# A change to a kernel

A Trainium2 kernel in raw Bass. Each change is traced through the code before it is run; then its result is given, and at the end why.

## The inputs

From the reference program:

~~~python
kernel_name = 'mk_conv_preact_d4_conv_nchw16_r2_c6fa05'
~~~

The reference program's inputs, by name, type and shape:

~~~text
x: float32 [8, 16, 112, 112]
L0_conv_w_qkv: float32 [48, 16]
L0_conv_w_proj: float32 [16, 16]
L0_conv_b_proj: float32 [16]
L0_conv_rel_pos_h: float32 [7, 1]
L0_conv_rel_pos_w: float32 [7, 1]
L1_conv_weight: float32 [16, 144]
L2_conv_W: float32 [4, 4, 48, 48, 3, 3]
L2_conv_b: float32 [4, 4, 48]
L3_conv_weight_int8: float32 [16, 16, 3, 3]
L3_conv_scale_weight: float32 [16]
L3_conv_bias: float32 [16]
~~~

## The kernel

This version passes the check below. Parts that the changes do not touch are left out, as marked.

~~~python
import numpy as np
import concourse.bass as bass
from concourse import mybir
from contextlib import ExitStack
FP32 = mybir.dt.float32
BF16 = mybir.dt.bfloat16
ALU = mybir.AluOpType
ACT = mybir.ActivationFunctionType
AX = mybir.AxisListType
B, CH, H, W = 8, 16, 112, 112
PW = 4
WPX = PW * PW
BLK = 8
BROWS = H // 4
XW = W // 2
BP = BLK * CH
WROWS = BROWS // PW
CHUNK = PW * XW
NWIN = XW // PW
SUBS = 2
SW = NWIN // SUBS
NSUB = WROWS * SUBS
G = H // 2
HG = G // 2
XP = W + 2
EPS = 1e-5
COLS, ROWS = 4, 4
RIGHT, UP, DOWN = 0, 1, 2
NQ = 4
QG = G // NQ
QX = W // NQ
QN = QG * QX
def cell_outs(col, row):
    if col == COLS - 1:
        return [RIGHT] if row == ROWS - 1 else [DOWN]
    return {0: [DOWN, RIGHT], ROWS - 1: [UP, RIGHT]}.get(row, [DOWN, UP, RIGHT])
def has_pair(col, row):
    return col > 0
def has_single(col, row):
    return col == 0 or 0 < row < ROWS - 1
CELLS = [(c, r) for c in range(COLS) for r in range(ROWS)]
LAST = (COLS - 1, ROWS - 1)
HALF_OF = {(0, 0): 1, (0, 1): 0, (0, 2): 1, (1, 0): 2, (1, 1): 0, (2, 0): 1, (2, 1): 0, (3, 0): 1, (3, 1): 0}
INPUT = ("input", 2)
def out_place(col, row, out):
    if out == RIGHT:
        return ("pair", row, 0)
    if out == UP:
        return ("pair", row - 1, 1)
    return ("half", HALF_OF[col, row]) if (col, row) in HALF_OF else ("pair", 3, 1)
def in_places(col, row):
    if col == 0:
        return [INPUT if row == 0 else out_place(0, row - 1, DOWN)]
    got = [("pair", row, 0), ("pair", row, 1)]
    return got + ([out_place(col, row - 1, DOWN)] if has_single(col, row) else [])
def single_place(col, row):
    return in_places(col, row)[-1]
def strips_of(col, row, u):
    return (u, u + 2) if has_single(col, row) else (2 * u, 2 * u + 1)
BODY = [((3, 0), 1), ((2, 2), 1), ((3, 1), 1), ((2, 3), 1), ((0, 0), 0), ((3, 2), 1), ((0, 1), 0), ((3, 3), 1),
        ((0, 2), 0), ((1, 0), 0), ((0, 3), 0), ((1, 1), 0), ((1, 2), 0), ((2, 0), 0), ((1, 3), 0), ((2, 1), 0)]
EARLY_BODY = [x for x in BODY if not x[1]]
LATE_BODY = [x for x in BODY if x[1]]
def units_of(body):
    return [(cell, o, u) for cell, late in body for o in cell_outs(*cell) for u in range(2)]
UNITS_F, UNITS, UNITS_L = units_of(EARLY_BODY), units_of(BODY), units_of(LATE_BODY)
NF, NB, NL = len(UNITS_F), len(UNITS), len(UNITS_L)
NS = NF + (B - 1) * NB + NL
def body_of(m):
    return (EARLY_BODY if m < 0 else LATE_BODY if m == B - 1 else BODY) if isinstance(m, int) else BODY
def units_in(m):
    return units_of(body_of(m))
def unit_base(m):
    return 0 if isinstance(m, int) and m < 0 else m * NB + NF
def n_dmas(key):
    return 2 if key[0] == "pair" else 6
# ... lines 77 to 79 left out
    def wrote(m, what, key):
        n[key] = n.get(key, 0) + n_dmas(key)
        need[m, what] = [(key, n[key])]
# ... lines 83 to 86 left out
        for (cell, late) in body_of(m):
# ... lines 88 to 93 left out
HALOS = count_halos()
def halo_values(m, what):
    if isinstance(m, int):
        return [(key, 16 * v) for key, v in HALOS[m, what]]
    got = []
    for (key, v), (_, v1) in zip(HALOS[0, what], HALOS[1, what]):
        for j in range(B - 2):
            assert (key, v + j * (v1 - v)) in HALOS[j, what]
        got.append((key, m * (16 * (v1 - v)) + 16 * v))
    return got
PE_FIRST = {0: [("qkv", 0, 0), ("conv1", 0, 0), ("conv1", 1, 0), ("mean2", 0, 0), ("var2", 0, 0), ("qkv", 1, 0)],
# ... lines 105 to 110 left out
PE_MID = {2: [("qkv", 1, 0)], 7: [("proj", 0, 0), ("qkv", 2, 0)], 12: [("proj", 1, 0), ("qkv", 3, 0)],
# ... lines 112 to 115 left out
PE_BEFORE = {2: [("qkv", 1, 0)], 7: [("proj", 0, 0), ("qkv", 2, 0)], 12: [("proj", 1, 0), ("qkv", 3, 0)],
# ... lines 117 to 120 left out
ACT_FIRST = {0: [("qkv", 0, 0), ("exp", 0, 0), ("qkv", 1, 0), ("exp", 1, 0)], 3: [("exp", 2, 0)],
# ... lines 122 to 125 left out
ACT_MID = {2: [("qkv", 1, 0), ("exp", 1, 0)], 5: [("exp", 2, 0)], 7: [("qkv", 2, 0), ("exp", 3, 0)],
# ... lines 127 to 130 left out
ACT_BEFORE = {2: [("qkv", 1, 0), ("exp", 1, 0)], 5: [("exp", 2, 0)], 7: [("qkv", 2, 0), ("exp", 3, 0)],
# ... lines 132 to 134 left out
SP_FIRST = {1: [("xb", 1), ("input", 0)], 30: [("xa", 2)], 44: [("conv1", 1)], 47: [("xb", 2)],
            49: [("input", 1)]}
SP_MID = {35: [("x3", -1)], 48: [("xa", 2)], 63: [("conv1", 1)], 66: [("xb", 2)], 67: [("input", 1)]}
SP_BEFORE = {35: [("x3", -1)], 62: [("conv1", 1)], 67: [("input", 1)]}
SP_LATE = {35: [("x3", -1)]}
SP_LAST = {NL - 4: [("last", 0)]}
SHARED_FIRST, SHARED_MID, SHARED_LATE, SHARED_LAST = [], [(0, 0), (0, 1), (0, 2), (0, 3)], [(0, 0), (0, 1), (0, 2), (0, 3)], [(3, 0), (2, 2), (3, 1), (2, 3), (3, 2)]
def shared_in(m):
    return {-1: SHARED_FIRST, B - 2: SHARED_LATE, B - 1: SHARED_LAST}.get(m, SHARED_MID) if isinstance(m, int) else SHARED_MID
def n_shared(m, end):
    return sum(cell in shared_in(m) for cell, _, _ in units_in(m)[:end])
def vec_value(m, k):
    ahead, per = n_shared(-1, NF), sum(cell in SHARED_MID for cell, _, _ in UNITS)
    if not isinstance(m, int):
        return m * per + ahead + n_shared(m, k + 1)
    if m < 0:
        return n_shared(m, k + 1)
    return ahead + min(m, B - 2) * per + (n_shared(B - 2, NB) if m == B - 1 else 0) + n_shared(m, k + 1)
def sides(m, first, mid, before, late={}, last={}):
    return {-1: first, B - 3: before, B - 2: late, B - 1: last}.get(m, mid) if isinstance(m, int) else mid
W_PAIR, W_SINGLE, _n = {}, {}, 0
for _c in CELLS:
    for _o in cell_outs(*_c):
        for _has, _at in ((has_pair, W_PAIR), (has_single, W_SINGLE)):
            if _has(*_c):
                _at[_c, _o] = _n
                _n += 3 * 32
W_ALL = _n
def conv_block(nc, x, wqkv, wproj, bproj, rel_bias, w1, wc, bc, w3, sw3, b3, g_all, ident, out):
    ctx = ExitStack()
    with ctx:
        def sb(name, shape, dt=FP32):
            return ctx.enter_context(nc.sbuf_tensor(name, shape, dt))
        def sem(name):
            return ctx.enter_context(nc.semaphore(name))
        x3_dram = nc.dram_tensor("x3_scratch", [B, 128, QG * W], FP32, kind="Internal").ap()
        prm_dram = nc.dram_tensor("prm_scratch", [2, B * 2 * CH], FP32, kind="Internal").ap()
        amax_dram = nc.dram_tensor("amax_scratch", [128], FP32, kind="Internal").ap()
        P = [sb(f"pair{r}", [128, G, XP]) for r in range(ROWS)]
        S = [sb(f"half{k}", [128, HG, XP]) for k in range(3)]
        X2 = sb("stream2", [128, QG, W])
        X1 = sb("stream1", [128, QG, W])
        w_all = sb("w_cells", [128, W_ALL])
        w_c1 = sb("w_conv1", [128, 3 * 32])
        b_cell = sb("b_cells", [128, 3 * len(CELLS)])
# ... lines 180 to 185 left out
        XA = sb("x_block", [BP, BROWS * XW])
        XB = sb("stream0", [128, QG, W])
        QKV = sb("qkv", [BP, 2, 3, CHUNK])
        E = sb("scores", [BP, 2, SW, WPX * WPX])
        mx = sb("score_max", [BP, SW * WPX])
        den = sb("softmax_sum", [BP, SW * WPX])
        att = sb("att", [BP, 3, CHUNK])
        st0 = sb("stats0", [BP, NQ, 6])
        st1 = sb("stats1", [BP, NQ, 6])
        st2 = sb("stats2", [128, NQ, 6])
        st3 = sb("stats3", [128, NQ, 6])
        mv0 = sb("meanvar0", [BP, 2])
        mv1 = sb("meanvar1", [BP, 2])
        mv2 = sb("meanvar2", [128, 2])
        cur3 = sb("meanvar3", [128, 4])
        all3 = sb("meanvar3_all", [128, 4, B])
        nm0 = sb("norm0", [BP, 4])
        nm1 = sb("norm1", [128, 4])
        nm2 = sb("norm2", [128, 4])
        nm3 = sb("norm3", [128, 4, B])
        dev1 = sb("deviation1", [BP, 1])
        ext = sb("extremes", [128, 2, B])
        amx = sb("extreme", [128, 1])
        prmF = sb("prm_last", [128, 2, 2])
        scF = sb("scale_last", [128, 8])
        swF = sb("sw_last", [128, 2])
        conv_ps = ctx.enter_context(nc.psum_tensor("conv_banks", [128, 4, 512], FP32))
        side_ps = ctx.enter_context(nc.psum_tensor("side_banks", [128, 3, 512], FP32))
        stat_ps = ctx.enter_context(nc.psum_tensor("stat_bank", [128, 512], FP32))
        relw = E[:, 0, 0, :]
        def stat(k):
            return stat_ps[:, CHUNK + 16 * k:CHUNK + 16 * (k + 1)]
        proj_ps = stat_ps[:, 0:CHUNK]
        E_LEN = SW * WPX * WPX
        spare = P[1][:].rearrange("p g x -> p (g x)")
        first_E = [E[:, 0], E[:, 1]] + [
            spare[0:BP, h * E_LEN:(h + 1) * E_LEN].rearrange("p (w a) -> p w a", w=SW) for h in range(2)]
        eye = spare[0:BP, 2 * E_LEN:2 * E_LEN + BP]
        def row_max(m):
            return m[:].unsqueeze(2).to_broadcast([BP, SW * WPX, WPX])
        def first_sum(kind, j):
            return conv_ps[0:BP, 2 * (kind == "num") + j % 2, 0:SW * WPX]
        flat = [t[:].rearrange("p g x -> p (g x)") for t in (*P, *S)]
        XF = [flat[t][:, 0:G * W] for t in range(2)]
        VF = flat[2]
        Q = [flat[3].bitcast(BF16)[:, t * G * XP:(t + 1) * G * XP].rearrange("p (g x) -> p g x", g=G)
             for t in range(2)]
        QH = [flat[4 + t].bitcast(BF16).rearrange("p (g x) -> p g x", g=G) for t in range(2)]
        w3f = w_all[:, 0:6 * 128]
        w3b = w_all[:, 6 * 128:9 * 128].bitcast(BF16)
        amaxF = w_all[:, 9 * 128:10 * 128]
        consts_in = sem("consts_in")
        zeroed = sem("zeroed")
        half_set = sem("half_set")
        relb_ready = sem("relb_ready")
        x_in = sem("x_in")
        xb_in = sem("xb_in")
        w_in = sem("w_in")
        conv_done = sem("conv_done")
        relu_done = sem("relu_done")
        vec_relu_done = sem("vec_relu_done")
        added = sem("added")
        finished = sem("finished")
        conv1_done = sem("conv1_done")
        added1 = sem("added1")
        moved = sem("moved")
        side_chain = sem("side_chain")
        conv1_chain = sem("conv1_chain")
        main_chain = sem("main_chain")
        held = sem("held")
        sp_held = sem("sp_held")
        pe_held = sem("pe_held")
        norm_sems = [{n: sem(f"{n}{k}") for n in ("meanvar_ready", "mean_done", "spread_ready",
                                                  "var_done", "base_ready", "rstd_done", "norm_ready")}
                     for k in range(4)]
        xn_ready = sem("xn_ready")
        qkv_done = sem("qkv_done")
        qkv_ready = sem("qkv_ready")
        scores_ready = sem("scores_ready")
        exp_done = sem("exp_done")
        att_ready = sem("att_ready")
        first_chain = sem("first_chain")
        first_max_ready = sem("first_max_ready")
        first_den_done = sem("first_den_done")
        first_weighted = sem("first_weighted")
        first_num_done = sem("first_num_done")
        proj_done = sem("proj_done")
        x1_ready = sem("x1_ready")
        c_ready = sem("c_ready")
        x3_stored = sem("x3_stored")
        halo = {("pair", r, g): sem(f"halo_{r}_{g}") for r in range(ROWS) for g in range(2)}
        halo[INPUT] = sem("halo_input")
        halo |= {("half", k): sem(f"halo_half{k}") for k in range(3)}
        amax_ready = sem("amax_ready")
        prm_out = sem("prm_out")
        prm_in = sem("prm_in")
        amax_in = sem("amax_in")
        xf_in = [sem(f"xf_in{t}") for t in range(2)]
        w3_in = sem("w3_in")
        w3_ready = sem("w3_ready")
        q_zeroed = sem("q_zeroed")
        last_chain = sem("last_chain")
        scales_ready = sem("scales_ready")
        v_ready = sem("v_ready")
        q_ready = sem("q_ready")
        q_halo = [[sem(f"q_halo{t}{h}") for h in range(2)] for t in range(2)]
        conv3_done = sem("conv3_done")
        scaled = sem("scaled")
        summed = sem("summed")
        out_stored = sem("out_stored")
        def wait_halos(eng, m, what, kinds=("pair", "half", "input")):
            for key, value in halo_values(m, what):
                if key[0] in kinds:
                    eng.wait_ge(halo[key], value)
        def unit_banks(k):
            return 2 * (k % 2)
        def unit_operands(k, cell, o, u, quarters):
            n = unit_banks(k)
            bias = 3 * CELLS.index(cell) + o
            key = out_place(*cell, o)
            far = has_single(*cell)
            for q in quarters:
                at = slice(32 * q, 32 * q + 32)
                cols = slice(1 + QX * q, 1 + QX * (q + 1))
                b_ap = b_cell[at, bias:bias + 1]
                if key[0] == "half" and far:
                    for h in range(2):
                        yield (S[key[1]][64 * h:64 * h + 32, QG * u:QG * (u + 1), cols],
                               conv_ps[at, n + h, 0:QN].rearrange("p (g j) -> p g j", j=QX), b_ap)
                    continue
                if key[0] == "half":
                    dst = S[key[1]][64 * u:64 * u + 32, :, cols].rearrange("p (b g) j -> p b g j", b=2)
                else:
                    own = P[key[1]][32 * key[2]:32 * key[2] + 32, :, cols]
                    if far:
                        dst = own.rearrange("p (b g) j -> p b g j", b=2)[:, :, QG * u:QG * (u + 1), :]
                    else:
                        dst = own[:, HG * u:HG * (u + 1), :].rearrange("p (b g) j -> p b g j", b=2)
                yield dst, conv_ps[at, n:n + 2, 0:QN].rearrange("p b (g j) -> p b g j", j=QX), b_ap
        def send_half(eng, key):
            T, s = S[key[1]], halo[key]
            for at in (0, 64):
                eng.dma_start(T[at + 32:at + 48, 1:HG], T[at + 16:at + 32, 0:HG - 1]).then_inc(s, 16)
                eng.dma_start(T[at + 48:at + 64, 0:HG - 1], T[at:at + 16, 1:HG]).then_inc(s, 16)
            eng.dma_start(T[96:112, 0], T[16:32, HG - 1]).then_inc(s, 16)
            eng.dma_start(T[48:64, HG - 1], T[64:80, 0]).then_inc(s, 16)
        block = ctx.enter_context(nc.Block())
        @block.sync
        def _(sp):
            def load_x(i):
                if not (isinstance(i, int) and i == 0):
                    sp.wait_ge(xn_ready, i * WROWS)
                for h in range(2):
                    for g in range(NQ):
                        at = 64 * h + 16 * g
                        sp.dma_start(XA[at:at + 16].rearrange("p (y w) -> p y w", w=XW),
                                     x[i][:, BROWS * g:BROWS * (g + 1), XW * h:XW * (h + 1)]).then_inc(x_in, 16)
            def load_xb(i):
                if not (isinstance(i, int) and i == 0):
                    sp.wait_ge(added1, i * NQ)
                for q in range(NQ):
                    for r in range(2):
                        at = 32 * q + 16 * r
                        sp.dma_start(XB[at:at + 16], x[i].rearrange("c (q g r) w -> q r c g w", q=NQ, r=2)[q, r]
                                     ).then_inc(xb_in, 16)
            def send_pair(key):
                T, own, s = P[key[1]], 32 * key[2], halo[key]
                at = 64 + own
                sp.dma_start(T[at:at + 16, 1:G], T[own + 16:own + 32, 0:G - 1]).then_inc(s, 16)
                sp.dma_start(T[at + 16:at + 32, 0:G - 1], T[own:own + 16, 1:G]).then_inc(s, 16)
            def send_input(i, which):
                sp.wait_ge(c_ready, i * 2 * NQ + (which + 1) * NQ)
                send_half(sp, INPUT)
            def side_step(m, kind, d):
                i = m + 1 + d
                if kind == "xb":
                    load_xb(i)
                elif kind == "xa":
                    load_x(i)
                elif kind == "conv1":
                    send_input(i, 0)
                elif kind == "input":
                    send_input(i, 1)
                elif kind == "x3":
                    store_x3(i)
                elif kind == "last":
                    sp.wait_ge(conv_done, NS - 4)
                    sp.sem_inc(sp_held, 1)
                    sp.wait_ge(x3_stored, (B - 1) * 16)
                    load_last(0, 0, 4)
                    load_last(1, 4, B - 1)
            def store_x3(i):
                sp.wait_ge(finished, i + 1)
                sp.dma_start(x3_dram[i], X2[:].rearrange("p g w -> p (g w)")).then_inc(x3_stored, 16)
            def load_last(t, first, end):
                for i in range(first, end):
                    o = 32 * (i % 4)
                    sp.dma_start(XF[t][o:o + 32].rearrange("p (q n) -> p q n", q=NQ),
                                 x3_dram[i].rearrange("(q p) n -> p q n", q=NQ)).then_inc(xf_in[t], 16)
            def body(m):
                for k, (cell, o, u) in enumerate(units_in(m)):
                    for kind, d in sides(m, SP_FIRST, SP_MID, SP_BEFORE, SP_LATE, SP_LAST).get(k, []):
                        side_step(m, kind, d)
                    if u == 1 and cell != LAST:
                        sp.wait_ge(relu_done, unit_base(m) + k + 1)
                        if cell in shared_in(m):
                            sp.sem_inc(sp_held, 1)
                            sp.wait_ge(vec_relu_done, vec_value(m, k))
                        key = out_place(*cell, o)
                        send_half(sp, key) if key[0] == "half" else send_pair(key)
            load_x(0)
            for dst, src in ((ga[:], g_all), (wq_sb[:], wqkv), (relb[:], rel_bias[0].partition_broadcast(BP)),
# ... lines 398 to 400 left out
                sp.dma_start(dst, src).then_inc(consts_in, 16)
            sp.dma_start(w_all[:], wc).then_inc(w_in, 16)
            load_xb(0)
            load_x(1)
# ... lines 405 to 411 left out
            body(B - 1)
            sp.wait_ge(conv_done, NS)
            sp.dma_start(w3f, w3).then_inc(w3_in, 16)
            store_x3(B - 1)
# ... lines 416 to 450 left out
        def _(pool):
            pool.memset(minus_half[:], -0.5).then_inc(half_set, 1)
            pool.wait_ge(half_set, 1)
            def clear(ap, counted, n):
                if n:
                    pool.wait_ge(counted, n)
                pool.memset(ap, 0.0).then_inc(counted, 1)
                return n + 1
            def rstd(i, k, nm, n):
                p = nm.shape[0]
                s = norm_sems[k]
                pool.wait_ge(s["base_ready"], i + 1)
                nc.gpsimd.tensor_tensor(nm[:, 2], nm[:, 1], minus_half[0:p, 0:n],
                                        ALU.pow).then_inc(s["rstd_done"], 1)
            def rstd_of(i, k):
                rstd(i, k, (nm0, nm1, nm2)[k][:].rearrange("p (k n) -> p k n", n=1), 1)
            rstd_of(0, 0)
            n = 0
            for T in (P[0], P[2], P[3], *S, P[1]):
                rows = T.shape[1]
                if T is P[1]:
                    pool.wait_ge(first_num_done, NSUB)
                n = clear(T[:, :, 0:XP:XP - 1], zeroed, n)
                for at, g in (((32, 0), (96, rows - 1)) if rows == HG else
                              ((64, 0), (96, 0), (64, rows - 1), (96, rows - 1))):
                    n = clear(T[at:at + 32, g, 1:XP - 1], zeroed, n)
            pool.wait_ge(zeroed, n)
            assert n == N_ZERO
# ... lines 479 to 497 left out
        def _(act):
            def side_step(m, kind, k):
                i = m + 2
                if kind == "qkv":
                    act.wait_ge(qkv_done, i * WROWS + k + 1)
                    if isinstance(m, int) and m == -2:
                        act.wait_ge(first_weighted, SUBS * max(k - 1, 0))
                    else:
                        act.wait_ge(att_ready, i * NSUB + SUBS * max(k - 1, 0))
                    nc.scalar.activation(QKV[:, k % 2], side_ps[0:BP, :, 0:CHUNK], ACT.Copy
                                         ).then_inc(qkv_ready, 1)
                else:
                    act.wait_ge(scores_ready, i * NSUB + k + 1)
                    e = first_E[k % 4] if isinstance(m, int) and m == -2 else E[:, k % 2]
                    nc.scalar.activation(e, e, ACT.Exp).then_inc(exp_done, 1)
            def empty(m, k, cell, o, u):
                act.wait_ge(conv_done, unit_base(m) + k + (2 if cell == LAST and u == 0 else 1))
                if (cell, o, u) == ((0, 3), RIGHT, 0) and not (isinstance(m, int) and m < 0):
                    act.wait_ge(added, m + 1)
                if cell == LAST:
                    n = unit_banks(k)
                    bias = 3 * CELLS.index(cell) + o
                    dst = P[3][:, 1:1 + QG, 1 + 2 * QX * u:1 + 2 * QX * (u + 1)].rearrange("p g (b j) -> p b g j", j=QX)
                    src = conv_ps[:, n:n + 2, 0:QN].rearrange("p b (g j) -> p b g j", j=QX)
                    nc.scalar.activation(dst, src, ACT.Relu, bias=b_cell[:, bias:bias + 1]).then_inc(relu_done, 1)
                    return
                for dst, src, b_ap in unit_operands(k, cell, o, u, range(2 if cell in shared_in(m) else NQ)):
                    done = nc.scalar.activation(dst, src, ACT.Relu, bias=b_ap)
                done.then_inc(relu_done, 1)
            def body(m):
                for k, (cell, o, u) in enumerate(units_in(m)):
                    for kind, j, d in sides(m, ACT_FIRST, ACT_MID, ACT_BEFORE).get(k, []):
                        side_step(m + d, kind, j)
                    empty(m, k, cell, o, u)
# ... lines 532 to 553 left out
            for s in range(28):
                act.wait_ge(conv3_done, s + 1)
                ps = conv_ps[:, s % 4, 0:4 * W]
                nc.scalar.activation(ps, ps, ACT.Identity, bias=swF[:, 1:2], scale=scF[:, 6:7]).then_inc(scaled, 1)
        @block.tensor
        def _(pe):
            def mean_step(i, k, mv, gmat, p, n=1):
                s = norm_sems[k]
                pe.wait_ge(s["meanvar_ready"], i + 1)
                nc.tensor.matmul(stat(k)[0:p, 0:n], gmat, mv[:, 0:n], start=True, stop=True).then_inc(s["mean_done"], 1)
            def var_step(i, k, mv, gmat, p, n=1):
                s = norm_sems[k]
                pe.wait_ge(s["spread_ready"], i + 1)
                nc.tensor.matmul(stat(k)[0:p, 0:2 * n], gmat, mv[:, 0:2 * n], start=True, stop=True
                                 ).then_inc(s["var_done"], 1)
            def conv1(i, attending, half):
# ... lines 570 to 572 left out
                else:
                    pe.wait_ge(added1, i * NQ + 1)
                pe.sem_inc(pe_held, 1)
                a, b = 2 * half, 2 * half + 1
                for xs in ((a, b), (b, a)):
                    for kx in range(3):
                        for s in range(NQ):
                            at = slice(64 * (s // 2), 64 * (s // 2) + 64)
                            xq = xs[s // 2]
                            rhs = S[INPUT[1]][at, QG * (s % 2):QG * (s % 2 + 1), QX * xq + kx:QX * (xq + 1) + kx]
                            done = nc.tensor.matmul(side_ps[32 * s:32 * s + 32, xq % 3, 0:QN],
                                                    w_c1[at, 32 * kx:32 * kx + 32], rhs, start=kx == 0, stop=kx == 2)
                done.then_inc(conv1_done, 1)
            def side_step(m, kind, k):
                i = m + 2
                if kind == "mean0":
                    if not (isinstance(i, int) and i == 0):
                        pe.wait_ge(norm_sems[1]["spread_ready"], i)
                        pe.sem_inc(pe_held, 1)
                    mean_step(i, 0, mv0, ga[:], BP)
                elif kind == "var0":
                    if not (isinstance(i, int) and i == 0):
                        pe.wait_ge(norm_sems[1]["base_ready"], i)
                        pe.sem_inc(pe_held, 1)
                    var_step(i, 0, mv0, ga[:], BP)
                elif kind == "mean1":
                    mean_step(i, 1, mv1, ga[:], BP)
                elif kind == "var1":
                    var_step(i, 1, mv1, ga[:], 128)
                elif kind == "mean2":
                    mean_step(m + 1, 2, mv2, ga[:], 128)
                elif kind == "var2":
                    var_step(m + 1, 2, mv2, ga[:], 128)
                elif kind == "conv1":
                    conv1(m + 1, 0 if isinstance(m, int) and m == B - 2 else 1, k)
                elif kind == "qkv":
                    pe.wait_ge(xn_ready, i * WROWS + k + 1)
                    pe.wait_ge(qkv_ready, i * WROWS + k)
                    if k and not (isinstance(m, int) and m == -2):
                        pe.wait_ge(added1, (m + 2) * NQ)
                    rhs = att[:, k % 3, :].rearrange("p (i w j) -> p w i j", i=PW, j=PW)
                    for o in range(3):
                        done = nc.tensor.matmul(side_ps[0:BP, o, 0:CHUNK], wq_sb[:, o, :], rhs, start=True, stop=True)
                    done.then_inc(qkv_done, 1)
                else:
                    pe.wait_ge(att_ready, i * NSUB + SUBS * (k + 1))
                    if not (isinstance(i, int) and i == 0 and k == 0):
                        pe.wait_ge(x1_ready, i * WROWS + k)
                    rhs = att[:, k % 3].rearrange("p (w g r j) -> p r g w j", g=2, r=2, j=PW)
                    for h in range(2):
                        dst = proj_ps.rearrange("p (g x) -> p g x", g=2)[:, :, XW * h:XW * (h + 1)]
                        for r in range(2):
                            done = nc.tensor.matmul(dst, wp_sb[:, h, r], rhs[:, r], start=r == 0, stop=r == 1)
                    done.then_inc(proj_done, 1)
            def conv_unit(m, k, cell, o, u, first):
                row = cell[1]
                n = unit_banks(k)
                if first:
                    wait_halos(pe, m, cell, ("pair",))
                if not (isinstance(m, int) and m < 0 and k < 2):
                    pe.wait_ge(relu_done, unit_base(m) + k - 1)
                    if k >= 2 and units_in(m)[k - 2][0] in shared_in(m):
                        pe.wait_ge(vec_relu_done, vec_value(m, k - 2))
                if cell == LAST:
                    for kx in range(3):
                        w = w_all[:, W_PAIR[cell, o] + 32 * kx:W_PAIR[cell, o] + 32 * kx + 32]
                        for b in range(2):
                            at = QX * (2 * u + b) + kx
                            for s in range(NQ):
                                done = nc.tensor.matmul(conv_ps[32 * s:32 * s + 32, n + b, 0:QN], w,
                                                        P[row][:, QG * s:QG * (s + 1), at:at + QX],
                                                        start=kx == 0, stop=kx == 2)
                    return done
                strips = strips_of(*cell, u)
                single = has_single(*cell)
                for kx in range(3) if has_pair(*cell) else []:
                    w = w_all[:, W_PAIR[cell, o] + 32 * kx:W_PAIR[cell, o] + 32 * kx + 32]
                    for b, s in enumerate(strips):
                        for q in range(NQ):
                            done = nc.tensor.matmul(conv_ps[32 * q:32 * q + 32, n + b, 0:QN], w,
                                                    P[row][:, QG * s:QG * (s + 1), QX * q + kx:QX * (q + 1) + kx],
                                                    start=kx == 0, stop=kx == 2 and not single)
                if single and first:
                    wait_halos(pe, m, cell, ("half",))
                if single and (first or not has_pair(*cell)):
                    pe.sem_inc(pe_held, 1)
                T = S[single_place(*cell)[1]] if single else None
                for kx in range(3) if single else []:
                    at = W_SINGLE[cell, o] + 32 * kx
                    for q in range(NQ):
                        for h in range(2):
                            rows = slice(64 * h, 64 * h + 64)
                            done = nc.tensor.matmul(conv_ps[32 * q:32 * q + 32, n + h, 0:QN], w_all[rows, at:at + 32],
                                                    T[rows, QG * u:QG * (u + 1), QX * q + kx:QX * (q + 1) + kx],
                                                    start=kx == 0 and not has_pair(*cell), stop=kx == 2)
                return done
            def body(m):
                seen = None
                for k, (cell, o, u) in enumerate(units_in(m)):
                    for kind, j, d in sides(m, PE_FIRST, PE_MID, PE_BEFORE).get(k, []):
                        side_step(m + d, kind, j)
                    if cell == (0, 0) and cell != seen:
                        wait_halos(pe, m, "input")
                    conv_unit(m, k, cell, o, u, cell != seen).then_inc(conv_done, 1)
                    seen = cell
            pe.wait_ge(consts_in, N_CONST * 16)
            def first_sums(kind, j, done_sem):
                e = first_E[j % 4].rearrange("p w (a b) -> p (w a) b", b=WPX)
                for b in range(WPX):
                    done = nc.tensor.matmul(first_sum(kind, j), eye, e[:, :, b], start=b == 0, stop=b == WPX - 1)
                done.then_inc(done_sem, 1)
            side_step(-2, "mean0", 0)
            side_step(-2, "var0", 0)
            side_step(-2, "qkv", 0)
            def first_den(j):
                pe.wait_ge(exp_done, j + 1)
                if j >= 2:
                    pe.wait_ge(att_ready, j - 1)
                first_sums("den", j, first_den_done)
            side_step(-2, "qkv", 1)
            first_den(0)
            for j in range(NSUB):
                if j % SUBS == 1 and j > SUBS:
                    side_step(-2, "proj", (j - 3) // SUBS)
                if j % SUBS == 1 and (j + 3) // SUBS < WROWS:
                    side_step(-2, "qkv", (j + 3) // SUBS)
                if j + 1 < NSUB:
                    first_den(j + 1)
                pe.wait_ge(first_weighted, j + 1)
                if j >= 2:
                    pe.wait_ge(att_ready, j - 1)
                first_sums("num", j, first_num_done)
            side_step(-2, "proj", WROWS - 1)
            side_step(-2, "mean1", 0)
            side_step(-2, "var1", 0)
            side_step(-1, "mean0", 0)
            side_step(-1, "var0", 0)
            pe.wait_ge(zeroed, N_ZERO)
            pe.wait_ge(w_in, 16)
            body(-1)
            with pe.Fori(0, B - 3) as m:
                body(m)
            body(B - 3)
            body(B - 2)
            body(B - 1)
            flat3 = all3[:].rearrange("p k b -> p (k b)")
            mean_step(0, 3, flat3, ga[:], 128, B)
            var_step(0, 3, flat3, ga[:], 128, B)
            pe.wait_ge(w3_ready, 1)
            pe.wait_ge(q_zeroed, N_QZERO)
            pe.wait_ge(relu_done, NS)
            for s in range(28):
                t, g = s // 14, 4 * (s % 14)
                if g % HG == 0:
                    pe.wait_ge(q_halo[t][g // HG], 8 * 16)
                if s >= 4:
                    pe.wait_ge(summed, s - 4 + 1)
                for q in range(6):
                    T, dx = (Q, QH)[q // 3][t], q % 3
                    done = nc.tensor.matmul(conv_ps[:, s % 4, 0:4 * W], w3b[:, q * 128:(q + 1) * 128],
                                            T[:, g:g + 4, dx:dx + W], start=q == 0, stop=q == 5)
                done.then_inc(conv3_done, 1)
        @block.vector
        def _(dve):
            class Chain:
                def __init__(self, s, per_image):
                    self.s, self.per, self.n, self.i = s, per_image, 0, 0
                def start(self, i):
                    self.i, self.n = i, 0
                def inc(self, ins):
                    self.n += 1
                    return ins.then_inc(self.s, 1)
                def wait(self):
                    dve.wait_ge(self.s, self.i * self.per + self.n)
                def hold(self):
                    self.wait()
                    dve.sem_inc(held, 1)
                def end(self):
                    assert self.n == self.per, self.n
# ... lines 752 to 756 left out
            def centre(i, k, ch, mv, dev, n=1):
                s = norm_sems[k]
                p = mv.shape[0]
                dve.wait_ge(s["mean_done"], i + 1)
                ch.inc(nc.vector.tensor_tensor(dev, mv[:, 0:n], stat(k)[0:p, 0:n], ALU.subtract))
                ch.wait()
                ch.inc(nc.vector.tensor_tensor(dev, dev, dev, ALU.mult))
                ch.wait()
                nc.vector.tensor_tensor(mv[:, n:2 * n], mv[:, n:2 * n], dev, ALU.add).then_inc(s["spread_ready"], 1)
            def spread(i, k, ch, nm, n=1):
                s = norm_sems[k]
                po = nm.shape[0]
                dve.wait_ge(s["var_done"], i + 1)
                ch.inc(nc.vector.tensor_copy(nm[:, 0:n], stat(k)[0:po, 0:n]))
                nc.vector.tensor_scalar(nm[:, n:2 * n], stat(k)[0:po, n:2 * n], EPS, None, ALU.add
                                        ).then_inc(s["base_ready"], 1)
                dve.wait_ge(s["rstd_done"], i + 1)
                ch.wait()
                nc.vector.scalar_tensor_tensor(nm[:, 3 * n:4 * n], nm[:, 0:n], -1.0, nm[:, 2 * n:3 * n],
                                               ALU.mult, ALU.mult).then_inc(s["norm_ready"], 1)
            def norm(i, k, ch, mv, dev, nm, n=1):
                centre(i, k, ch, mv, dev, n)
                spread(i, k, ch, nm, n)
            def block_stats(k, rows, st, mv, ch):
                for c in range(NQ):
                    ch.inc(nc.vector.bn_stats(st[:, c, :], rows[:, c * QN:(c + 1) * QN]))
                ch.hold()
                nc.vector.bn_aggr(mv[:], st[:].rearrange("p c k -> p (c k)")).then_inc(norm_sems[k]["meanvar_ready"], 1)
            def normalise_chunk(i, k):
                if k == 0:
                    dve.wait_ge(norm_sems[0]["norm_ready"], i + 1)
                    dve.sem_inc(held, 1)
                dve.wait_ge(proj_done, i * WROWS + max(k - 2, 0))
                nc.vector.tensor_scalar(att[:, k % 3], XA[:, k * CHUNK:(k + 1) * CHUNK], nm0[:, 2:3], nm0[:, 3:4],
                                        ALU.mult, ALU.add).then_inc(xn_ready, 1)
            def normalise_stream(n, nm, i, last_read=None):
                X = (XB, X1)[n - 1]
                dve.wait_ge(norm_sems[n]["norm_ready"], i + 1)
                if n == 1 and last_read is not None:
                    dve.sem_inc(held, 1)
                    dve.wait_ge(conv_done, last_read)
                for q in range(NQ):
                    at = slice(32 * q, 32 * q + 32)
                    h, lo = q // 2, QG * (q % 2)
                    nc.vector.tensor_scalar(S[INPUT[1]][64 * h:64 * h + 32, lo:lo + QG, 1:W + 1], X[at], nm[at, 2:3],
                                            nm[at, 3:4], ALU.mult, ALU.add).then_inc(c_ready, 1)
            def empty(m, cells):
                for k, (cell, o, u) in enumerate(units_in(m)):
                    if cell not in cells:
                        continue
                    dve.wait_ge(conv_done, unit_base(m) + k + 1)
                    for dst, src, b_ap in unit_operands(k, cell, o, u, range(2, NQ)):
                        done = nc.vector.tensor_scalar(dst, src, b_ap, 0.0, ALU.add, ALU.max)
                    done.then_inc(vec_relu_done, 1)
            def products(i, j, ch, e):
                k, s = divmod(j, SUBS)
# ... lines 813 to 823 left out
            def scores(i, j, ch, e, m):
                ea = e.rearrange("p w (a b) -> p (w a) b", a=WPX)
                products(i, j, ch, e)
                dve.wait_ge(scores_ready, i * NSUB + j)
                ch.inc(nc.vector.tensor_reduce(m[:], ea, AX.X, ALU.max))
                ch.wait()
                nc.vector.tensor_tensor(ea, ea, row_max(m), ALU.subtract).then_inc(scores_ready, 1)
# ... lines 831 to 847 left out
            def residual(i, k):
                dve.wait_ge(proj_done, i * WROWS + k + 1)
                if k == 0:
                    dve.sem_inc(held, 1)
                    dve.wait_ge(xb_in, (i + 1) * N_LOAD * 16)
                rows = XB[:].rearrange("p g w -> p (g w)")[:, k * CHUNK:(k + 1) * CHUNK]
                nc.vector.scalar_tensor_tensor(rows, proj_ps, bp_sb[:, 0:1], rows, ALU.add, ALU.add
                                               ).then_inc(x1_ready, 1)
            def stream_stats(ch, X, st):
                rows = X[:].rearrange("p g w -> p (g w)")
                for c in range(NQ):
                    ch.inc(nc.vector.bn_stats(st[:, c, :], rows[:, c * QN:(c + 1) * QN]))
            def first_weigh(j):
                k, s = divmod(j, SUBS)
                lo, hi = s * SW * WPX, (s + 1) * SW * WPX
                e4 = first_E[j % 4].rearrange("p w (a b) -> p w a b", a=WPX)
                v = QKV[:, k % 2, 2, lo:hi].rearrange("p (w a) -> p w a", a=WPX).unsqueeze(2).to_broadcast([BP, SW, WPX, WPX])
                dve.wait_ge(first_den_done, j + 1)
                nc.vector.tensor_tensor(e4, e4, v, ALU.mult).then_inc(first_weighted, 1)
            def first_divide(j):
                k, s = divmod(j, SUBS)
                lo, hi = s * SW * WPX, (s + 1) * SW * WPX
                if j:
                    dve.wait_ge(att_ready, j)
                first.inc(nc.vector.reciprocal(den[:], first_sum("den", j)))
                dve.wait_ge(first_num_done, j + 1)
                first.wait()
                nc.vector.tensor_tensor(att[:, k % 3, lo:hi], first_sum("num", j), den[:], ALU.mult).then_inc(att_ready, 1)
# ... lines 876 to 912 left out
            def add_conv1(i):
                second.start(i)
                for xq in range(NQ):
                    dve.wait_ge(conv1_done, i * 2 + xq // 2 + 1)
                    cols = slice(QX * xq, QX * (xq + 1))
                    src = side_ps[:, xq % 3, 0:QN].rearrange("p (g j) -> p g j", j=QX)
                    nc.vector.tensor_tensor(X1[:, :, cols], src, XB[:, :, cols], ALU.add).then_inc(added1, 1)
                dve.wait_ge(added1, (i + 1) * NQ)
# ... lines 921 to 927 left out
            def finish(m, i):
                main_.start(i)
                dve.wait_ge(moved, i + 1)
                dve.sem_inc(held, 1)
                dve.wait_ge(relu_done, unit_base(m) + 1 + units_in(m).index((LAST, RIGHT, 1)))
                nc.vector.tensor_tensor(X2[:], P[3][:, 1:1 + QG, 1:W + 1], X2[:], ALU.add).then_inc(added, 1)
                dve.wait_ge(added, i + 1)
                stream_stats(main_, X2, st3)
                rows = X2[:].rearrange("p g w -> p (g w)")
                main_.inc(nc.vector.tensor_reduce(cur3[:, 2:3], rows, AX.X, ALU.max))
                nc.vector.tensor_reduce(cur3[:, 3:4], rows, AX.X, ALU.min).then_inc(finished, 1)
                main_.hold()
                main_.inc(nc.vector.bn_aggr(cur3[:, 0:2], st3[:].rearrange("p c k -> p (c k)")))
# ... lines 941 to 944 left out
            def move_stream(i):
                if not (isinstance(i, int) and i == 0):
                    dve.wait_ge(x3_stored, i * 16)
                nc.vector.tensor_copy(X2[:], X1[:]).then_inc(moved, 1)
            def body(m):
                early, late = isinstance(m, int) and m < 0, isinstance(m, int) and m >= B - 2
                if late:
                    if m < B - 1:
                        add_conv1(m + 1)
                        empty(m, SHARED_LATE[:-1])
                        finish(m, m)
                        empty(m, SHARED_LATE[-1:])
                        move_stream(m + 1)
                    else:
                        empty(m, SHARED_LAST)
                        finish(m, m)
                    return
                i = m + 2
                side.start(i - 1)
                scores(i, 0, side, E[:, 0], mx)
                add_conv1(m + 1)
                for j in range(NSUB):
                    if j % SUBS == 0 and j // SUBS + 1 < WROWS:
                        normalise_chunk(i, j // SUBS + 1)
                    if j + 1 < NSUB:
                        scores(i, j + 1, side, E[:, (j + 1) % 2], mx)
                    if not early and j == 7:
                        empty(m, [(0, 3)])
                    weigh(i, j)
                    if not early and j == 4:
                        empty(m, [(0, 0)])
                    if not early and j == 5:
                        empty(m, [(0, 1)])
                    if not early and j == 6:
                        empty(m, [(0, 2)])
                    if not early and j == 6:
                        finish(m, m)
                    if j == 9:
                        move_stream(m + 1)
                    if j > SUBS and j % SUBS == 1:
                        residual(i, j // SUBS - 1)
                last_read = unit_base(m) + 1 + units_in(m).index(((1, 1), RIGHT, 1))
                more = not (isinstance(m, int) and m == B - 3)
                turn(i, side, last_read, more)
                if more:
                    side.end()
# ... lines 991 to 1017 left out
            dve.wait_ge(w3_in, 16)
            dve.wait_ge(conv_done, NS)
            nc.vector.tensor_copy(w3b, w3f).then_inc(w3_ready, 1)
            dve.wait_ge(prm_in, 9 * 16)
# ... lines 1022 to 1041 left out
            for s in range(28):
                t, g = s // 14, 4 * (s % 14)
                xc = XF[t][:, g * W:(g + 4) * W]
                dve.wait_ge(scaled, s + 1)
                nc.vector.tensor_tensor(xc, conv_ps[:, s % 4, 0:4 * W], xc, ALU.add).then_inc(summed, 1)
N_CONST = 11
N_LOAD = 2 * NQ
N_ZERO = 5 * ROWS + 3 * 3
N_QZERO = 8
ROUND = 1.5 * 2.0 ** 23
SIDE_CHAIN = 2 * (NQ + 3) + NSUB * 7
CONV1_CHAIN = NQ + 3
MAIN_CHAIN = NQ + 3
def _stationary(w, out, chans, kx, kind):
    lhs = np.zeros((128, 32), w.dtype)
    for blk in range(8):
        half, grp, s = (blk // 4, blk // 2 % 2, blk % 2) if kind == "pair" else (blk // 2 % 2, 0, blk % 2)
        ri = (-1, 2)[s] if half else s
        ch = 16 * chans[grp]
        for ro in range(2):
            ky = ri - ro + 1
            if 0 <= ky < 3:
                lhs[16 * blk:16 * blk + 16, 16 * ro:16 * ro + 16] = w[16 * out:16 * out + 16, ch:ch + 16, ky, kx].T
    return lhs
def _arrays(a):
# ... lines 1067 to 1070 left out
    for k in range(BLK):
        s = slice(k * CH, (k + 1) * CH)
        for o in range(3):
            wqkv[s, o, s] = a["L0_conv_w_qkv"][o * CH:(o + 1) * CH].T
        for r in range(2):
            at = 32 * (k % NQ) + 16 * r
            wproj[s, k // NQ, r, at:at + CH] = a["L0_conv_w_proj"].T
    grid = np.stack(np.meshgrid(np.arange(PW), np.arange(PW), indexing="ij")).reshape(2, -1)
    idx = grid[:, :, None] - grid[:, None, :] + (PW - 1)
    rel = np.stack([a["L0_conv_rel_pos_h"][idx[0].ravel(), 0], a["L0_conv_rel_pos_w"][idx[1].ravel(), 0]])
    w1 = a["L1_conv_weight"].reshape(CH, CH, 3, 3)
    w1s = np.concatenate([_stationary(w1, 0, [0], kx, "single") for kx in range(3)], 1)
    wc = np.zeros((128, W_ALL), f)
    for kind, at in (("pair", W_PAIR), ("single", W_SINGLE)):
        for (cell, o), m in at.items():
            chans = [0, 1] if kind == "pair" else [2 if has_pair(*cell) else 0]
            for kx in range(3):
                wc[:, m + 32 * kx:m + 32 * kx + 32] = _stationary(a["L2_conv_W"][cell], o, chans, kx, kind)
    bc = np.tile(a["L2_conv_b"].reshape(len(CELLS) * 3, CH).T, (8, 1))
    w3 = np.zeros((128, 6, 128), f)
    w8 = a["L3_conv_weight_int8"]
    for q in range(6):
        half, kx = q // 3, q % 3
        for m in range(4):
            for s in range(2):
                ri = (-1, 2)[s] if half else s
                for ro in range(2):
                    if 0 <= ri - ro + 1 < 3:
                        w3[m * 32 + 16 * s:m * 32 + 16 * s + 16, q, m * 32 + 16 * ro:m * 32 + 16 * ro + 16] = (
                            w8[:, :, ri - ro + 1, kx].T)
    group = np.arange(CH) // 2
    same = (group[:, None] == group[None, :]).astype(f)
    g_all = np.tile(same, (BLK, BLK)) / (2 * BLK)
    return {
        "x": x, "wqkv": wqkv, "wproj": wproj, "bproj": np.tile(a["L0_conv_b_proj"], BLK)[:, None],
        "rel_bias": rel, "w1": w1s, "wc": wc, "bc": bc, "w3": w3.reshape(128, -1),
        "sw3": np.tile(a["L3_conv_scale_weight"], 8)[:, None], "b3": np.tile(a["L3_conv_bias"], 8)[:, None],
# ... lines 1108 to 1110 left out
def kernel(**inputs):
# ... lines 1112 to 1117 left out
    args = [nc.dram_tensor(n, v.shape, mybir.dt.from_np(v.dtype), kind="ExternalInput").ap()
            for n, v in arrays.items()]
    args.append(nc.dram_tensor("out_dram", (B, CH, H, W), FP32, kind="ExternalOutput").ap())
# ... lines 1121 to 1124 left out
~~~

## The check

Each version is built for the chip and then run in the instruction-level simulator with its race detector on. The run must end, and the outputs must be finite and agree with the reference within bounds. A version can fail by a data race, a semaphore race, a deadlock, NaN or inf, wrong values, a read of memory that it has not written, or a refusal by the build. The simulator fills memory that was never written with NaN and refuses most reads of bytes that still belong to an earlier tile. The race detector takes semaphore waits and drains, with what follows from them, as order. Queue order serves between TensorE's matmuls and transposes, except in the row-tile case below; on another engine it does not order a compute instruction's write after an earlier compute instruction's read, whatever the distance. It also counts as data races, when nothing orders them, two engines on one PSUM bank and 32-partition quadrant, reads included; two matmuls from different row tiles of one tiling mode into one bank and quadrant; and two Pool instructions in which different Q7 cores both read or both write the same 16 partitions, the cores being counted from each operand's start partition. A wait on an engine's compute instruction covers its earlier compute instructions. Most reads of SBUF or PSUM bytes last written under another tensor's name are refused, padding included.

## Change 1, to the kernel above

~~~diff
--- before.py
+++ after.py
@@ -666,6 +666,29 @@
                                                     T[rows, QG * u:QG * (u + 1), QX * q + kx:QX * (q + 1) + kx],
                                                     start=kx == 0 and not has_pair(*cell), stop=kx == 2)
                 return done
+            def first_cell_units(m, k, o):
+                cell = (0, 0)
+                if not (isinstance(m, int) and m < 0 and k < 2):
+                    pe.wait_ge(relu_done, unit_base(m) + k)
+                    for j in (k - 2, k - 1):
+                        if units_in(m)[j][0] in shared_in(m):
+                            pe.wait_ge(vec_relu_done, vec_value(m, j))
+                pe.sem_inc(pe_held, 1)
+                T = S[single_place(*cell)[1]]
+                for kx in range(3):
+                    at = W_SINGLE[cell, o] + 32 * kx
+                    for phase in range(2):
+                        for part in (1, 0):
+                            u = (phase + part) % 2
+                            for q in range(NQ):
+                                for h in range(2):
+                                    rows = slice(64 * h + 32 * part, 64 * h + 32 * part + 32)
+                                    done = nc.tensor.matmul(
+                                        conv_ps[32 * q:32 * q + 32, 2 * u + h, 0:QN], w_all[rows, at:at + 32],
+                                        T[rows, QG * u:QG * (u + 1), QX * q + kx:QX * (q + 1) + kx],
+                                        start=kx == 0 and phase == 0, stop=kx == 2 and phase == 1)
+                            if kx == 2 and phase == 1:
+                                done.then_inc(conv_done, 1)
             def body(m):
                 seen = None
                 for k, (cell, o, u) in enumerate(units_in(m)):
@@ -673,7 +696,11 @@
                         side_step(m + d, kind, j)
                     if cell == (0, 0) and cell != seen:
                         wait_halos(pe, m, "input")
-                    conv_unit(m, k, cell, o, u, cell != seen).then_inc(conv_done, 1)
+                    if cell == (0, 0):
+                        if u == 0:
+                            first_cell_units(m, k, o)
+                    else:
+                        conv_unit(m, k, cell, o, u, cell != seen).then_inc(conv_done, 1)
                     seen = cell
             pe.wait_ge(consts_in, N_CONST * 16)
             def first_sums(kind, j, done_sem):
~~~

### Trace

1. The diff, hunk by hunk.
 - Hunk 1 adds `first_cell_units(m, k, o)`. It touches `conv_ps` banks 0 to 3 in all four quadrants, reads `w_all` and `S[2]` in 32-row slices, waits on `relu_done` and `vec_relu_done`, and increments `pe_held` and `conv_done` (twice per call).
 - Hunk 2 makes `body` call it at `u == 0` of cell (0,0) and nothing at `u == 1`. Every other cell still goes through `conv_unit(...).then_inc(conv_done, 1)`.

2. Where the cell stands. `cell_outs(0, 0)` is `[DOWN, RIGHT]`, so the cell has four units. In `EARLY_BODY` the cell is first, at k = 0 to 3. In `BODY` the cells before it give (3,0) 2, (2,2) 6, (3,1) 2 and (2,3) 4 units, 14 in all, so k = 14 to 17. `LATE_BODY` does not hold it. The `u == 0` calls therefore come at k = 0, 2, 14 and 16, all even. `unit_banks(k) = 2 * (k % 2)` gives 0 for u = 0 and 2 for u = 1. The new `conv_ps[..., 2 * u + h, ...]` thus names the banks from which `unit_operands` reads. Bank naming agrees.

3. Are the banks free before the joint writes? Both bank pairs are overwritten at once, so units k-2 and k-1 must be emptied.
 - `pe.wait_ge(relu_done, unit_base(m) + k)` covers ACT's share of both.
 - The loop over `(k - 2, k - 1)` waits `vec_relu_done` where the cell is shared. At m = -1, k = 2, `shared_in(-1)` is empty and `relu_done` must reach 2. At a middle m, k = 14, units 12 and 13 belong to (2,3), which is not shared, so `relu_done` suffices. At k = 16, units 14 and 15 are (0,0), which is shared, and both values are waited for.
 - At m = -1, k = 0 no wait is made. Earlier users of `conv_ps` are the first attention sums; the old code skipped waiting at k = 0 and at k = 1 too. DVE's reads end with `att_ready`, and PE's `side_step(-2, "proj", WROWS - 1)` waits `att_ready` to NSUB before the body. That closes all four banks.

4. Can the stronger waits deadlock? At k = 16 PE needs units 14 and 15 emptied. ACT needs `conv_done` of those units, and both increments come from the k = 14 call. DVE runs `empty(m, [(0, 0)])` in unit order and empties 14 and 15 before asking for 16. PE side steps listed at 15 run after conv 15 as before, and those at 17 run after conv 17 instead of between the two. Conv 17 itself waits only on units already issued. The side lists are partly left out. No cycle appears in the printed lines.

5. Are `conv_done` counts right? At kx = 2, phase 1, the parts run 1 then 0, with u = (1 + 1) % 2 = 0 first and u = 1 second. So the first increment belongs to unit k and the second to k + 1, one each. Unit k's last write is in phase 1, part 1, which carries the increment. The Trainium skill's TensorE page says matmuls end in program order, so the increment covers earlier writes. The count over the body is unchanged, and `conv_done` totals such as NS stand.

6. Is the arithmetic the same? The old single path contracts 64 rows at `64 * h`. The new one splits them into rows 64h to 64h+31 and 64h+32 to 64h+63, with the same rows in weights and data. For bank 2u + h each of the three kx adds both parts once. The start is at kx = 0, phase 0: u = 1 with part 1, u = 0 with part 0. That is the first write to each bank and quadrant, so `first_mm` does not wipe a partial sum later. The stop is at kx = 2, phase 1. In issue order the sums are right, apart from rounding order. Operand starts at 0, 32, 64 and 96 are legal tile positions, and outputs start at 32q. Nothing here for the build to refuse.

7. Which row tile writes which bank? K = 32 and M = 32 place each matmul in tile (64h + 32 part, 32q) of the 32-row mode. For h = 0, kx = 0:
 - phase 0, part 1: u = 1, row tile 32 writes bank 2;
 - phase 0, part 0: u = 0, row tile 0 writes bank 0;
 - phase 1, part 1: u = 0, row tile 32 writes bank 0;
 - phase 1, part 0: u = 1, row tile 0 writes bank 2.
 So bank 0, quadrant q is written by row tile 0 and then by row tile 32. The same happens in bank 2 in the other direction. With h = 1 row tiles 64 and 96 do so in banks 1 and 3.

8. Does anything order those two writes? Between phases there is no wait, no drain and no semaphore instruction; the only increment is the one at kx = 2, phase 1, and PE waits on nothing inside the loops. At bank 0, quadrant 0, the row-tile-0 matmul is followed by seven others (q, h) and then by the row-tile-32 matmul. The phase scheme keeps neighbours of one phase on different banks, yet the phase boundary puts part 0, u = 0 directly before part 1, u = 0. Queue order is the only candidate. The PSUM page of the Trainium skill says that different row tiles cannot access one bank at the same time and software must synchronise them; it records a collision error, or silently wrong sums, for two row tiles of one tiling mode in one bank and quadrant. The check likewise excepts row tiles from queue order. Here the count is QN = 14 × 28 = 392 columns. The conflict stays open.

9. Did the replaced code avoid this? In `conv_unit` the single path writes bank n + h from rows at 64h, so one row tile owns each bank. `conv1` writes quadrant s from row half s // 2, so one row tile owns each quadrant. For cells with pairs, the 128-row and 64-row matmuls are of different tiling modes. The new function is the first place where two tiles of one mode share a bank and quadrant. Splitting the 64-row contraction into accumulating 32-row halves is what brings it in.

10. Remaining places. The halo wait `wait_halos(pe, m, "input")` still precedes the first call, so both halves' reads are covered. ACT reads banks 0 and 1 after the first increment while PE writes banks 2 and 3, with no shared bank. These raise nothing.

11. Weighing. Waits, counts, bank naming and start flags all hold. The unordered pair in `conv_ps` exists at the first call, `body(-1)` with k = 0, on every schedule, and recurs in every call. The forecast is a data race: row tiles 0 and 32 (and 64 and 96) into the same PSUM bank and quadrant.

Verdict before the run: it fails with a data race (chance of passing: 5 in 100).

### Result

The version failed with a data race.

~~~text
PsumBankConflict: PSUM bank conflict (core 0): PE WRITE(conv_banks) and the earlier PE WRITE(conv_banks) both use PSUM bank 0, partitions 0-31, and nothing orders them: the earlier instruction is PE instruction #568 and engine PE is only synchronized with PE instructions through #556. PSUM collision: two Tensor Engine matmuls from different row tiles (stationary operands at SBUF partitions 0 and 32, tiling mode 32x32) write the same PSUM bank quadrant (partitions 0-31 and 0-31) without ordering. The PE array runs different row tiles of one tiling mode concurrently; on trn2 this is NRT error 1004 (PSUM_COLLISION) at 4 or more fp32 columns per matmul and silently wrong sums at 1-2 columns.
Prior Instruction I-3680 :  PE Matmult out=[dt.float32@conv_banks_set:[[2048, 32], [1, 392]]] in=[dt.float32@half2_set:[[3192, 32], [114, 14], [1, 28]], dt.float32@w_cells_set:[[4608, 32], [1, 32]]] start_tensor_calc=True stop_tensor_calc=False tile_size=(32, 32) tile_position=(0, 0) 
Current Instruction I-3688 :  PE Matmult out=[dt.float32@conv_banks_set:[[2048, 32], [1, 392]]] in=[dt.float32@half2_set+102144:[[3192, 32], [114, 14], [1, 28]], dt.float32@w_cells_set+147456:[[4608, 32], [1, 32]]] start_tensor_calc=False stop_tensor_calc=False tile_size=(32, 32) tile_position=(32, 0) 
~~~

## Trying a fix

Step 8 found it: I-3680 (row tile 0, bank 0, partitions 0-31) and I-3688 (row tile 32), with only queue order between. Each kx turnover repeats it in banks 2 and 3. Running phases outermost leaves one handover per call, needing a PE completion wait.

~~~diff
--- before.py
+++ after.py
@@ -256,4 +256,5 @@
         sp_held = sem("sp_held")
         pe_held = sem("pe_held")
+        row_tiles_done = sem("row_tiles_done")
         norm_sems = [{n: sem(f"{n}{k}") for n in ("meanvar_ready", "mean_done", "spread_ready",
                                                   "var_done", "base_ready", "rstd_done", "norm_ready")}
@@ -676,7 +677,11 @@
                 pe.sem_inc(pe_held, 1)
                 T = S[single_place(*cell)[1]]
-                for kx in range(3):
-                    at = W_SINGLE[cell, o] + 32 * kx
-                    for phase in range(2):
+                for phase in range(2):
+                    if phase:
+                        done.then_inc(row_tiles_done, 1)
+                        pe.wait_ge(row_tiles_done, (m + 1) * 2 + cell_outs(*cell).index(o) + 1)
+                        pe.sem_inc(pe_held, 1)
+                    for kx in range(3):
+                        at = W_SINGLE[cell, o] + 32 * kx
                         for part in (1, 0):
                             u = (phase + part) % 2
~~~

Within a phase each bank now has one row tile for all kx, and the wait on phase 0's last matmul covers its earlier ones. Start and stop still mark each bank's first and last write, and conv_done still rises for u = 0 first. The new risk is the count: two calls per body from m = -1 give 1, 2, then 3, 4, matching the formula. A hidden later fault remains possible but seems unlikely. Chance of passing: 88 in 100.

The patched version passed the check.

The run confirms that a wait at the one handover suffices in the simulator; the patched version was not run on a chip. It cures the fault: PE waits for the last matmul of phase 0, so the row tiles of one bank are ordered. It gives up the overlap across that handover and keeps the pairing of row tiles inside a phase. The `pe_held` increment was not tested alone, so its need is unproven.

## Why change 1 failed

The deciding rule stands in the Trainium skill's PSUM page and in the check: different row tiles of one tiling mode must not write one bank and quadrant unordered, and queue order does not serve there. Before the change, `conv_unit` kept each bank of this cell to one row tile, at `64 * h`. On a chip, by that page, 392 columns would give error 1004.

The trace in hindsight. The forecast was right, and steps 7 and 8 decided it. Step 4 is false in "run after conv 15 as before": the old `body` ran any side steps listed at k = 15 before `conv_unit` of 15, so their order would have changed too. That step also leaned on side lists partly left out; the passing run of the patched version settles its deadlock doubt in the simulator. Step 8 follows only the boundary between phases and omits the one between successive `kx`; the patched version removes that one by making the phase the outer loop. The same run bears out the counts of step 5, and the sums of step 6 with the phases outermost.

To carry over. When matmuls from different row tiles of one tiling mode write one PSUM bank and quadrant, check that each change of row tile there, at every loop boundary, is ordered by a completion wait, a drain or what follows from them, since TensorE queue order does not suffice there.
